# A change to a kernel

A Trainium2 kernel in raw Bass. Each change is traced through the code before it is run; then its result is given, and at the end why.

## The inputs

The reference program's inputs, by name, type and shape:

~~~text
x: float32 [16, 256, 256]
ctx_1024: float32 [16, 256, 256]
L0_attn_in_proj_w: float32 [256, 544]
L0_attn_conv_w: float32 [4, 1, 544]
L0_attn_conv_b: float32 [544]
L0_attn_theta: float32 [1, 1, 32, 8, 4]
L0_attn_decay_slopes: float32 [28]
L0_attn_anchor_slopes: float32 [4]
L0_attn_score_scale: float32 [32]
L0_attn_deriv_logits: float32 [3]
L0_attn_norm_scale: float32 [64]
L0_attn_W_re: float32 [32, 8]
L0_attn_W_im: float32 [32, 8]
L0_attn_out_proj_w: float32 [256, 256]
L0_xattn_Wq: float32 [256, 256]
L0_xattn_bq: float32 [256]
L0_xattn_Wk: float32 [256, 256]
L0_xattn_bk: float32 [256]
L0_xattn_Wv: float32 [256, 256]
L0_xattn_bv: float32 [256]
L0_xattn_Wo: float32 [256, 256]
L0_xattn_bo: float32 [256]
L0_ffn_W_Q: float32 [256, 256]
L0_ffn_W_K: float32 [256, 256]
L0_ffn_W_O: float32 [256, 256]
L0_ffn_W_inv: float32 [256, 256]
L0_ffn_V_fwd: float32 [8, 256, 64]
L0_ffn_W_fwd: float32 [8, 256, 64]
L0_ffn_U_fwd: float32 [8, 256, 64]
L0_ffn_b_fwd: float32 [8, 256]
L0_ffn_V_inv: float32 [8, 256, 64]
L0_ffn_W_inv_exp: float32 [8, 256, 64]
L0_ffn_U_inv: float32 [8, 256, 64]
L0_ffn_b_inv: float32 [8, 256]
L0_ffn_router_w1: float32 [256, 256]
L0_ffn_router_b1: float32 [256]
L0_ffn_router_w2: float32 [8, 256]
L0_ffn_router_b2: float32 [8]
L0_ffn_alpha_bi: float32 []
L0_ffn_expert_bias: float32 [8]
~~~

## The kernel

This version passes the check below. Parts that the changes do not touch are left out, as marked.

~~~python
import concourse.bass as bass
from concourse import mybir
from contextlib import ExitStack
import math
import numpy as np
F32 = mybir.dt.float32
F32R = mybir.dt.float32r
BF16 = mybir.dt.bfloat16
I32 = mybir.dt.int32
ALU = mybir.AluOpType
ACT = mybir.ActivationFunctionType
AX = mybir.AxisListType
P = 128
B, L, D = 16, 256, 256
AT_CORR, AT_TOPK, AT_WEIGHTS, AT_APPLY, AT_BACK = 2, 3, 5, 5, 7
SEQ = 2
T = SEQ * L
NCHUNK = B // SEQ
NQ = T // P
DT = D // P
# ... lines 21 to 25 left out
KEXP, R = 8, 64
NJ = 2 * KEXP * R // P
# ... lines 28 to 31 left out
WIDTHS = dict(ident=P, heads=2 * HEADS, headm=8, pos=L, rn=2, m0=2, sign=2, alpha=1, own=1, scores=6, slope=1, deriv=8,
              taps=NZ * TAPS, conv_b=NZ, theta=2 * M, y=2 * M * HD, scale=2 * M)
COLUMN = {}
C_END = 0
for _name, _width in WIDTHS.items():
# ... lines 37 to 56 stand in the diff
    return [(kind, n) for n in over for kind in kinds.split()]
LAYER_NORM = each("res", range(2)) + each("stats aggr", range(NQ))
NORM = each("norm", range(NQ))
Z_ORDER = [0, 1, 2, 3]
PE_A = Steps("pe_a", ["zs"] + each("z", Z_ORDER) + each("pe", range(2))
             + each("y", range(M)) + ["S"] + each("fe out", range(2)))
VEC_A = Steps("vec_a", [("tap", j, t) for j in Z_ORDER for t in (2, 1, 0)] + [("stap", t) for t in (2, 1, 0)]
              + ["clip", "expo", "plow", "den", "guard", "w", "wd", "flow"]
              + each("p2 g gf y", range(2)) + each("frac mom scan", range(UNITS))
              + [] + LAYER_NORM)
ACT_A = Steps("act_a", each("silu p1", range(2)) + ["zs", "exp", "phigh", "e", "ln", "f", "fhigh"]
              + each("z", Z_ORDER) + each("turns abs cos sin sq", range(UNITS)) + NORM)
POOL_A = Steps("pool_a", each("rstd", range(4)))
SPEC = ["qa", "qb", "ka", "kb", "va", "vb"]
PE_B = Steps("pe_b", each("xf cf out", range(2)) + ["ot"] + SPEC + ["corr", "wt", "wf"])
ACT_B = Steps("act_b", each("xf cf", range(2)) + ["ot"] + SPEC + ["exp", "wt"] + NORM)
# ... lines 73 to 79 stand in the diff
POOL_C = Steps("pool_c", each("rstd", range(8)))
VEC_C = Steps("vec_c", ["cum", "max", "sub", "sum", "inv", "weight", "hi", "r1", "mid", "r2", "lo"]
              + each("cw prod", range(NJ)) + LAYER_NORM)
BANK_A = {("zs",): 2, ("z", 0): 1, ("out", 0): 0, ("out", 1): 0, ("z", 1): 0, ("pe", 0): 2, ("pe", 1): 2,
          ("z", 2): 1, ("z", 3): 0, ("Y", 0): 2, ("Y", 1): 0, ("S",): 1, ("fe", 0): 1, ("fe", 1): 1}
H = P // 2
def halves(h):
    return [(0, 0), (1, 3)] if h == 0 else [(0, 1), (1, 2)]
BANK_B = {("cf", 0): 3, ("cf", 1): 4, ("xf", 0): 3, ("xf", 1): 4, ("qa",): 3, ("qb",): 4, ("ka",): 3,
          ("kb",): 4, ("va",): 3, ("vb",): 4, ("corr",): 3, ("wt",): 4, ("wf",): 3, ("ot", 0): 4,
# ... lines 90 to 92 left out
for _j in range(NJ):
# ... lines 94 to 96 left out
for _j in range(1, NJ, 2):
# ... lines 98 to 103 left out
def before(banks, i, group):
    order = list(banks)
    mine = [g for g in order if banks[g] == banks[group]]
# ... lines 107 to 110 left out
def bank_z(i, j):
    return 4 + j if is_first(i) and j >= 2 else BANK_A[("z", j)]
def staged(step):
    def run(i, *which):
        if i is not None:
            step(i, *which)
    return run
def is_first(i):
    return isinstance(i, int) and i == 0
def decoder_kernel(nc, x, ctx_in, out_proj, wq, bq, wk, bk, wv, bv, wo, bo, f_q, f_k, f_ot, f_invt, v_fwd,
                   w_fwd, u_fwd, v_inv, w_inv, u_inv, r_w1t, r_b1, r_b2, alpha, ebias,
                   consts, r_w2t, b_both, in_proj, x_t, dft, idft, expand, select, out):
    ctx = ExitStack()
    with ctx:
        def sb(name, shape, dt=F32):
            return ctx.enter_context(nc.sbuf_tensor(name, shape, dt))
        def sem(name):
            return ctx.enter_context(nc.semaphore(name))
        ctx.enter_context(nc.allow_non_contiguous_dma("small weights, once"))
        cst = sb("cst", [P, C_END])
        def column(name):
            return cst[:, COLUMN[name]]
        ident = column("ident")
        hsel = column("heads").rearrange("p (h k) -> p h k", h=2)
# ... lines 135 to 140 left out
        dl = column("deriv")
# ... lines 142 to 151 left out
        wopj = sb("wopj", [P, DT, D])
# ... lines 153 to 157 left out
        wqs, wks, wvs, wos = (sb(n, [P, DT, D]) for n in ("wqs", "wks", "wvs", "wos"))
        bsel = sb("bsel", [P, 2, P], BF16)
        brow = sb("brow", [P, 3, D], BF16)
        fdft = sb("fdft", [P, 2, L])
        fidft = sb("fidft", [P, 2, L])
        mv = sb("mv", [P, DT, 2, KEXP * R])
        mw = sb("mw", [P, DT, 2, KEXP * R])
        mr = sb("mr", [P, DT, 2, D])
        up = sb("up", [P, NJ, D])
        bp = sb("bp", [P, D])
        bp3 = sb("bp3", [P, PARTS, D], BF16)
        identb = sb("identb", [P, P], BF16)
        w2t = sb("w2t", [P, DT, 32])
        fold2 = sb("fold2", [P, H])
        negi = sb("negi", [SEQ * XH, SEQ * XH])
        rb1 = sb("rb1", [P, DT])
        rb2 = sb("rb2", [P, 2])
        acol = sb("acol", [P, 2])
        half_ = sb("half_", [P, NQ])
        eps_ = sb("eps_", [P, NQ])
        seen = sb("seen", [P, 3])
# ... lines 179 to 207 left out
        prod = sb("prod", [P, NJ, T])
        hT = prod[:, 0:4, :]
        xs_c = prod[:, 4:6, :].rearrange("p t (h d) -> p (t h) d", d=D)
        lg = sb("lg", [P, NQ * 2, KEXP])
# ... lines 212 to 215 left out
        lr = sb("lr", [P, NQ * 2, KEXP])
# ... lines 217 to 221 left out
        fq = spec[:, 0, :].rearrange("p (t n) -> p t n", t=DT)
        fk = spec[:, 1, :].rearrange("p (t n) -> p t n", t=DT)
        raw_v = [prod[:, 2 * n:2 * n + 2, :] for n in range(4)]
        raw_u = [qkv[:, 2 * n:2 * n + 2, :] for n in range(2)]
        fot = qkv[:, 5, :].rearrange("p (t n) -> p t n", t=DT)
        fit = x2t[:, 0, :].rearrange("p (t n) -> p t n", t=DT)
        frt = x2t[:, 1, :].rearrange("p (t n) -> p t n", t=DT)
        nqt = cum[:, 0, :].rearrange("p (t n) -> p t n", t=DT)
        nkt = cum[:, 1, :].rearrange("p (t n) -> p t n", t=DT)
        selraw = cs[:, :, :].rearrange("p a (b n) -> p (a b) n", n=P)
        bt = x2[:, 2, :].rearrange("p (t n) -> p t n", t=DT)
        c32t = x1[0:NS, 1, 0:16]
        spread_raw = acc[:, 0, :, :].rearrange("p a n -> p (a n)")[:, 0:SEQ * (D + P)].rearrange("p (b n) -> p b n", b=SEQ)
        bqk = cor[0:1, 0:2, :]
        borow, bvo = cor[0:1, 2, :], cor[0:1, 3, :]
        bmid = cor[0:1, 3:5, :].rearrange("p a n -> p (a n)").bitcast(BF16)[:, 0:3 * D].rearrange("p (a n) -> p a n", a=3)
        bvcol = lg[:, 0, 0:DT]
        ps = ctx.enter_context(nc.psum_tensor("ps", [P, 8, T], F32))
        for steps in (PE_A, ACT_A, VEC_A, POOL_A, PE_B, ACT_B, VEC_B, POOL_B, PE_C, ACT_C, VEC_C, POOL_C):
# ... lines 241 to 247 stand in the diff
        made, folded, zeroed = sem("made"), sem("folded"), sem("zeroed")
        parts, placed = sem("parts"), sem("placed")
        block = ctx.enter_context(nc.Block())
        def tok(ap, i):
            return ap[i * SEQ:(i + 1) * SEQ] if isinstance(i, int) else ap[bass.ds(i * SEQ, SEQ)]
        def rows(ap, i):
# ... lines 254 to 279 stand in the diff
            sp.dma_start(xt[0][:, :, :], x_t[0]).then_inc(xa_in[0], 16)
            sp.dma_start(win[:, :, :], in_proj.rearrange("(t p) n -> p t n", p=P)).then_inc(w_attn, 16)
            def load_x(i):
                if i > 1:
                    sp.wait_ge(*PE_A.at(i - 2, "zs"))
                    sp.wait_ge(*PE_A.at(i - 2, "z", 3))
                sp.dma_start(xt[i % 2][:, :, :], x_t[i]).then_inc(xa_in[i % 2], 16)
            def load_residual(i):
                if not is_first(i):
                    sp.wait_ge(*PE_B.at(i - 1, "xf", 1))
                sp.dma_start(xs_a[:, :, :], rows(x, i)).then_inc(xr_in, 16)
            def load_ctx(i):
                if not is_first(i):
                    sp.wait_ge(*PE_B.at(i - 1, "cf", 1))
                sp.dma_start(cin[:, :, :], rows(ctx_in, i)).then_inc(ctx_loaded, 16)
# ... lines 295 to 307 stand in the diff
            load_ctx(1)
            load_residual(1)
            load_residual(2)
            load_ctx(2)
            store(0, 0)
# ... lines 313 to 315 left out
            load_ctx(3)
# ... lines 317 to 321 left out
            load_ctx(4)
# ... lines 323 to 325 left out
            load_ctx(5)
            load_ctx(6)
# ... lines 328 to 334 left out
            load_ctx(7)
            store(5, 0)
            store(5, 1)
            store(6, 0)
            store(6, 1)
# ... lines 340 to 348 stand in the diff
        @block.tensor
        def _(pe):
            mm = nc.tensor.matmul
            def product(dst, lhs, rhs):
                for t in range(DT):
                    last = mm(dst, lhs(t), rhs(t), start=(t == 0), stop=(t == DT - 1))
                return last
# ... lines 356 to 365 stand in the diff
                    last = product(o[0:1, 0:D], lambda r: bvcol[:, r:r + 1], lambda r: wos[:, r, :])
                elif kind in ("nq", "nk"):
                    w = fq if kind == "nq" else fk
                    last = product(o[:, 0:D], lambda r: fit[:, r, t * P:(t + 1) * P], lambda r: w[:, r, :])
                elif kind in ("mv", "mw", "mr"):
                    br = name[1]
                    if name == ("mv", 1, 0):
                        pe.wait_ge(folded, FOLD.index(("nk", 1)) + 1)
                    lhs, rhs = {"mv": ((fq, nqt), (raw_v[0], raw_v[2])), "mw": ((fk, nkt), (raw_v[1], raw_v[3])),
                                "mr": ((fq, nqt), (frt, frt))}[kind]
                    last = product(o[:, 0:D if kind == "mr" else KEXP * R],
                                   lambda r: lhs[br][:, r, t * P:(t + 1) * P], lambda r: rhs[br][:, r, :])
                elif kind == "up":
                    u, c = raw_u[t // 4], (t % 4) * P
                    last = product(o[:, 0:D], lambda r: u[:, r, c:c + P], lambda r: fot[:, r, :])
                else:
                    last = product(o[:, 0:D], lambda r: bt[:, r, :], lambda r: fot[:, r, :])
                last.then_inc(made, 1)
            def free_a(i, *name):
# ... lines 385 to 387 left out
                kind, *n = prev
                if kind == "zs":
                    pe.wait_ge(*VEC_A.at(i, "stap", 0))
                elif kind == "z":
                    pe.wait_ge(*VEC_A.at(i, "tap", n[0], 0))
                elif kind == "S":
                    pe.wait_ge(*VEC_A.at(i, "wd"))
                else:
                    pe.wait_ge(*VEC_A.at(i, {"pe": "g", "fe": "gf", "Y": "y", "out": "res"}[kind], n[0]))
                return ps[:, BANK_A[name], :]
            def free_b(i, *name):
# ... lines 399 to 401 left out
                if prev[0] in ("corr", "out"):
                    pe.wait_ge(*VEC_B.at(i, *(prev if prev[0] == "corr" else ("res", prev[1]))))
                elif prev[0] == "ot":
                    pe.wait_ge(*VEC_B.at(i, "ot", 1))
                elif prev[0] == "wf":
                    pe.wait_ge(*VEC_B.at(i, "w3"))
# ... lines 408 to 410 left out
            def free_c(i, *name):
# ... lines 412 to 417 left out
                elif is_first(i) or bank < 5:
                    if is_first(i) and bank > 5:
# ... lines 420 to 435 left out
            def a_scores(i):
                o = free_a(i, "zs")
                pe.wait_ge(xa_in[i % 2], 16 * (i // 2) + 16)
                if is_first(i):
                    pe.wait_ge(w_small, 16)
                    pe.wait_ge(w_attn, 16)
# ... lines 442 to 446 left out
            def spread_heads(o, spread):
                for b in range(SEQ):
                    last = mm(o[:, b * L:(b + 1) * L], spread[:, b, :], pair[:, :], start=True, stop=True)
                return last
            @staged
            def a_spread(i, h):
                o = free_a(i, "pe", h)
                if is_first(i) and h == 0:
# ... lines 455 to 459 left out
            def a_project(i, j):
                o = ps[:, bank_z(i, j), :] if is_first(i) and j >= 2 else free_a(i, "z", j)
# ... lines 462 to 466 left out
            def a_sums(i, m):
                if is_first(i) and m == 0:
                    pe.wait_ge(zeroed, SHAPED)
# ... lines 470 to 474 left out
                for c in range(2):
                    for h in range(2):
                        for r in range(2):
                            src, dst = slice(r * H, (r + 1) * H), slice((r ^ h) * H, ((r ^ h) + 1) * H)
                            last = mm(ps[dst, BANK_A[("Y", r)], :], wy[src, 1 - c, m, :], sc[src, (2 * m + h) % 4, c, :],
# ... lines 480 to 494 left out
                o = free_a(i, "fe", h)
                pe.wait_ge(*VEC_A.at(i, "flow"))
                pe.wait_ge(*ACT_A.at(i, "fhigh"))
                spread_heads(o, psel[:, :, h * P:(h + 1) * P]).then_inc(*PE_A.tick("fe", h))
# ... lines 499 to 504 stand in the diff
                        last = mm(o[:, (q % 2) * D:(q % 2 + 1) * D], zc[:, 2 + t, q * P:(q + 1) * P],
                                  wopj[:, t, :], start=(t == 0), stop=(t == DT - 1))
                last.then_inc(*PE_A.tick("out", n))
# ... lines 508 to 513 stand in the diff
                    d = o[:, b * L:(b + 1) * L].rearrange("p (a h k) -> p h a k", a=2, h=2)
                    for h in range(2):
                        last = mm(d[:, h, :, :], src[:, h, b, t * P:(t + 1) * P],
                                  fdft[:, 0, :].rearrange("p (a h k) -> p h a k", a=2, h=2)[:, h, :, :], start=True, stop=True)
                last.then_inc(*PE_B.tick(name, t))
            @staged
            def b_spectrum(i, name):
                k = SPEC.index(name)
                o = free_b(i, name)
                first = 0 if name[0] == "q" else 2
                w = {"q": wqs, "k": wks, "v": wvs}[name[0]]
                pe.wait_ge(*ACT_B.at(i, "xf" if first == 0 else "cf", 1))
                biased = name in ("qa", "ka")
                for b in range(SEQ):
                    for t in range(DT):
                        c = b * L + (k % 2) * P
                        last = mm(o[:, b * D:(b + 1) * D], spec[:, first + t, c:c + P], w[:, t, :],
# ... lines 531 to 535 left out
            def b_corr(i):
                o = free_b(i, "corr")
                pe.wait_ge(*VEC_B.at(i, "cb2"))
                for part in range(2):
                    last = mm(o[0:BH, 0:L], cspec[:, part, :], fidft[:, part, :], start=(part == 0), stop=(part == 1))
                last.then_inc(*PE_B.tick("corr"))
            @staged
            def b_wt(i):
                o = free_b(i, "wt")
                pe.wait_ge(*VEC_B.at(i, "wn"))
# ... lines 546 to 550 left out
            def b_wf(i):
                o = free_b(i, "wf")
                pe.wait_ge(*ACT_B.at(i, "wt"))
                for part in range(2):
                    for h in range(2):
                        last = mm(o[:, part * BH:(part + 1) * BH], fdft[:, h, part * P:(part + 1) * P], wtt[:, h, :],
# ... lines 557 to 559 left out
            def b_back(i):
                bank = [free_b(i, "ot", r) for r in range(2)]
                pe.wait_ge(*VEC_B.at(i, "o"))
                for t in range(DT):
                    for b in range(SEQ):
                        at = slice((t * SEQ + b) * P, (t * SEQ + b + 1) * P)
                        for part in range(2):
                            for half in range(2):
                                for r in range(2):
                                    src = slice(r * H, (r + 1) * H)
# ... lines 570 to 651 left out
            def c_out(i, n):
                o = ps[:, bank_c(i)[("out", n)], :] if is_last(i) else free_c(i, "out", n)
                pe.wait_ge(*VEC_C.at(i, "prod", NJ - 1))
                if is_first(i):
                    pe.wait_ge(placed, 16 * PARTS)
                for q in range(2 * n, 2 * n + 2):
                    for j in (range(NJ - 1, NJ) if is_last(i) else range(NJ)):
# ... lines 659 to 703 left out
            a_spread(1, 1)
            a_project(1, 2)
            a_project(1, 3)
            fold(21)
            fold(22)
# ... lines 709 to 716 stand in the diff
            b_transform(0, "xf", 1)
            b_spectrum(0, "qa")
            b_spectrum(0, "qb")
            a_sums(1, 0)
            b_spectrum(0, "ka")
# ... lines 722 to 1234 left out
        def _(act):
# ... lines 1236 to 1243 left out
            act.wait_ge(chain, 2)
            A(c32t[:, 9:10], c32t[:, 8:9], ACT.Exp).then_inc(act_s, 1)
            act.wait_ge(chain, 4)
            A(dl[:, 4:7], dl[:, 0:3], ACT.Exp).then_inc(act_s, 1)
            act.wait_ge(chain, 5)
# ... lines 1249 to 1251 left out
            def fold(k):
                name, o = FOLD[k], ps[:, fold_bank(FOLD[k]), :]
                kind, t = name[0], name[-1]
                act.wait_ge(made, k + 1)
                if kind in ("mv", "mw", "mr"):
                    w = D if kind == "mr" else KEXP * R
                    dst, src = {"mv": mv, "mw": mw, "mr": mr}[kind][:, t, name[1], :], o[:, 0:w]
                elif kind == "up":
                    dst, src = up[:, t, :], o[:, 0:D]
                elif kind == "bp":
                    act.wait_ge(zeroed, 4)
                    dst, src = bp[:, :], o[:, 0:D]
                elif kind == "bo":
                    dst, src = bvo, o[0:1, 0:D]
                else:
                    dst, src = {"nq": nqt, "nk": nkt}[kind][:, t, :], o[:, 0:D]
                if name == ("up", 0):
                    act.wait_ge(ready, 2)
                if kind == "up" and t >= NJ // 2:
                    A(dst, src, ACT.Identity, scale=acol[:, 0:1]).then_inc(folded, 1)
                elif kind == "bp":
                    A(dst, src, ACT.Identity, scale=acol[:, 1:2]).then_inc(folded, 1)
                else:
                    A(dst, src, ACT.Copy).then_inc(folded, 1)
# ... lines 1276 to 1286 left out
            def a_scores(i):
                act.wait_ge(*PE_A.at(i, "zs"))
                if is_first(i):
                    act.wait_ge(ready, 1)
# ... lines 1291 to 1348 left out
            def a_squares(i, u):
                act.wait_ge(*VEC_A.at(i, "scan", u))
                m, h = divmod(u, 2)
                if m == 0:
                    dst = acc[:, h, :, :]
                    if not is_first(i):
                        act.wait_ge(*PE_A.at(i - 1, "S"))
                else:
                    dst = sq[:, h, :, :]
# ... lines 1358 to 1372 left out
            def b_transform(i, name, t):
                first = 2 if name == "cf" else 0
# ... lines 1375 to 1378 left out
                A(spec[:, first + t, :], ps[:, BANK_B[(name, t)], :], ACT.Copy).then_inc(*ACT_B.tick(name, t))
# ... lines 1380 to 1387 left out
            def b_exp(i):
                tables(EXP_LN)
                act.wait_ge(*VEC_B.at(i, "negmax"))
# ... lines 1391 to 1418 left out
            def c_logits(i):
# ... lines 1420 to 1422 left out
                A(lgT[:, :], ps[:, bank_c(i)[("logit",)], :], ACT.Identity, bias=rb2[:, 0:1]).then_inc(*ACT_C.tick("logit"))
# ... lines 1424 to 1430 left out
            def c_tile(i, j):
# ... lines 1432 to 1434 left out
                elif not is_first(i):
                    act.wait_ge(*VEC_C.at(i - 1, "prod", NJ - 2 + j))
# ... lines 1437 to 2047 left out
        def _(pool):
            G = nc.gpsimd
            for t in (rb2[:, :], bp[:, :], wcols[:, :, :], bsel[:, :, :], brow[:, :, :]):
                G.memset(t, 0.0).then_inc(zeroed, 1)
            G.memset(mask[:, :], 1.0).then_inc(zeroed, 1)
            pool.wait_ge(zeroed, 6)
            G.memset(mask[:, :].rearrange("p (s l) -> p s l", l=L)[:, :, 0:1], 0.0).then_inc(zeroed, 1)
            pool.wait_ge(w_small, 16)
            G.tensor_tensor(yraw, yraw, scale.unsqueeze(2).broadcast_to([P, 2 * M, HD]), ALU.mult).then_inc(zeroed, 1)
            pool.wait_ge(zeroed, 8)
            for c in range(2):
                for m in range(M):
                    G.tensor_tensor(wy[:, c, m, :].rearrange("p (k n) -> p k n", n=HD),
                                    yraw[:, c * M + m, :].unsqueeze(1).broadcast_to([P, H // HD, HD]),
                                    headm.unsqueeze(2).broadcast_to([P, H // HD, HD]), ALU.mult).then_inc(zeroed, 1)
            G.tensor_tensor(fold2[:, :], ident[:, 0:H], ident[:, H:P], ALU.add).then_inc(zeroed, 1)
            G.tensor_tensor(negi[:, :], ident[0:BH, BH:2 * BH], ident[0:BH, 0:BH], ALU.subtract).then_inc(zeroed, 1)
            def bias_parts():
                pool.wait_ge(ready, 2)
                pool.wait_ge(folded, len(FOLD))
                for n in range(PARTS):
                    if n:
                        pool.wait_ge(parts, 2 * n - 1)
                        G.tensor_tensor(bp[:, :], bp[:, :], bp3[:, n - 1, :], ALU.subtract).then_inc(parts, 1)
                        pool.wait_ge(parts, 2 * n)
                    G.tensor_copy(bp3[:, n, :], bp[:, :]).then_inc(parts, 1)
# ... lines 2074 to 2077 left out
            def c_rstd(i, n):
                q, sums = slice(2 * n, 2 * n + 2), rs[2]
                pool.wait_ge(*VEC_C.at(i, "aggr", 2 * n + 1))
                G.tensor_tensor(sums[:, 0, q], mvr[2][:, q, 1], eps_[:, q], ALU.add).then_inc(*POOL_C.tick("rstd", 4 * n))
# ... lines 2082 to 2087 left out
            def rstd(i, k, VEC, OWN):
                pool.wait_ge(*VEC.at(i, "aggr", NQ - 1))
                G.tensor_tensor(rs[k][:, 0, :], mvr[k][:, :, 1], eps_[:, :], ALU.add).then_inc(*OWN.tick("rstd", 0))
# ... lines 2091 to 2096 left out
            def a_accumulate(i, u):
# ... lines 2098 to 2103 left out
                G.dma_start(acc[:, h, :, :], sq[:, h, :, :], accum_op=ALU.add).then_inc(added[h], 16)
# ... lines 2105 to 2186 left out
        def _(dve):
            V = nc.vector
            TS, TT, STT = V.tensor_scalar, V.tensor_tensor, V.scalar_tensor_tensor
            count = [0]
            def link(ins):
                ins.then_inc(chain, 1)
                count[0] += 1
                dve.wait_ge(chain, count[0])
# ... lines 2195 to 2199 left out
            dve.wait_ge(w_small, 16)
            link(TS(c32t[:, 12:13], slope, -1.0, None, ALU.mult))
            link(TT(c32t[:, 8:9], slope, c32t[:, 12:13], ALU.min))
            link(V.tensor_reduce(dl[:, 3:4], dl[:, 0:3], AX.X, ALU.max))
            link(TS(dl[:, 0:3], dl[:, 0:3], dl[:, 3:4], None, ALU.subtract))
            dve.wait_ge(act_s, 1)
            link(TS(u1, e, 1.0, None, ALU.add))
            link(TS(c32t[:, 12:13], u1, 1.0, None, ALU.subtract))
            link(TS(c32t[:, 13:14], u1, 1.0, None, ALU.is_equal))
            link(TT(c32t[:, 12:13], c32t[:, 12:13], c32t[:, 13:14], ALU.add))
            link(V.reciprocal(c32t[:, 12:13], c32t[:, 12:13]))
            dve.wait_ge(act_s, 3)
            link(TT(c32t[:, 14:15], c32t[:, 11:12], c32t[:, 13:14], ALU.add))
            link(TT(c32t[:, 14:15], c32t[:, 14:15], e, ALU.mult))
            link(TT(c32t[:, 14:15], c32t[:, 14:15], c32t[:, 12:13], ALU.mult))
            link(TS(c32t[:, 15:16], slope, 0.0, None, ALU.max))
            link(TT(c32t[:, 6:7], c32t[:, 14:15], c32t[:, 15:16], ALU.add))
            link(TT(c32t[:, 12:13], c32t[:, 6:7], sgn, ALU.mult))
            link(TT(c32t[:, 13:14], c32t[:, 6:7], off, ALU.mult))
            link(TS(lt[:, :], pos[0:NS, :], c32t[:, 12:13], c32t[:, 13:14], ALU.mult, ALU.add))
            link(TS(thn, thn, 1.0 / (2.0 * math.pi), None, ALU.mult))
            dve.wait_ge(act_s, 2)
            link(V.tensor_reduce(dl[:, 3:4], dl[:, 4:7], AX.X, ALU.add))
            link(V.reciprocal(dl[:, 3:4], dl[:, 3:4]))
            link(TS(dw[:, 0:3], dl[:, 4:7], dl[:, 3:4], None, ALU.mult))
# ... lines 2225 to 2233 stand in the diff
                for r in (0, 32, 64):
# ... lines 2235 to 2241 stand in the diff
                link(TT(bias, bias, brow[0:1, :, :], ALU.subtract))
                link(V.tensor_copy(bmid, bias))
                link(V.tensor_copy(brow[32:33, :, :], bmid))
# ... lines 2245 to 2256 stand in the diff
                z = ps[:, bank_z(i, j), :].rearrange("p (b l) -> p b l", b=SEQ)
                if tap == 2:
                    dve.wait_ge(*ACT_A.at(i, "z", j))
                else:
                    dve.wait_ge(*VEC_A.at(i, "tap", j, tap + 1))
                STT(o[:, :, s:L], z[:, :, 0:L - s], cw[:, j, tap:tap + 1], o[:, :, s:L], ALU.mult, ALU.add)\
# ... lines 2263 to 2268 left out
            def a_scores(i):
                z = ps[0:NS, BANK_A[("zs",)], 0:L]
                for tap in (2, 1, 0):
# ... lines 2272 to 2276 left out
                    STT(zs[:, n:L], z[:, 0:L - n], sw[:, tap:tap + 1], zs[:, n:L], ALU.mult, ALU.add)\
                        .then_inc(*VEC_A.tick("stap", tap))
                dve.wait_ge(*VEC_A.at(i, "stap", 0))
                TS(zs[:, :], zs[:, :], sw[:, 5:6], 20.0, ALU.mult, ALU.min).then_inc(*VEC_A.tick("clip"))
                dve.wait_ge(*VEC_A.at(i, "clip"))
                STT(zs[:, :], zs[:, :], -20.0, lt[:, :], ALU.max, ALU.add).then_inc(*VEC_A.tick("expo"))
            @staged
            def a_split(i):
# ... lines 2285 to 2287 left out
                TT(pair[NS:2 * NS, :], zs[:, :], pair[0:NS, :].bitcast(F32), ALU.subtract)\
                    .then_inc(*VEC_A.tick("plow"))
            @staged
            def a_den(i):
# ... lines 2292 to 2295 left out
                V.tensor_tensor_scan(den[:, :], mask[0:NS, 1:2].broadcast_to([NS, L]), zs[:, :], 0.0, ALU.mult, ALU.add)\
                    .then_inc(*VEC_A.tick("den"))
                dve.wait_ge(*VEC_A.at(i, "den"))
                TS(den[:, :], den[:, :], 1e-4, None, ALU.max).then_inc(*VEC_A.tick("guard"))
            @staged
            def a_fraction(i, u):
                m, h = divmod(u, 2)
                dve.wait_ge(*ACT_A.at(i, "turns", u))
                STT(frac[:, u % 2, :], zc[:, h, :], thn[:, h, m:m + 1], kturn[:, u % 2, :], ALU.mult, ALU.subtract)\
# ... lines 2305 to 2328 left out
            def a_weight(i):
                dve.wait_ge(*PE_A.at(i, "S"))
                dve.wait_ge(*ACT_A.at(i, "e"))
                TT(den[:, :], ps[0:NS, BANK_A[("S",)], 0:L], den[:, :], ALU.add).then_inc(*VEC_A.tick("w"))
                dve.wait_ge(*VEC_A.at(i, "w"))
                TT(den[:, :], ps[NS:2 * NS, BANK_A[("S",)], 0:L], den[:, :], ALU.add).then_inc(*VEC_A.tick("wd"))
# ... lines 2335 to 2371 left out
            def b_fold(i, name):
                if name == "cf":
                    dve.wait_ge(ctx_loaded, 16 * i + 16)
                    TT(ch[:, 1, :, :], ch[:, 0, :, :], ch[:, 1, :, :], ALU.subtract).then_inc(*VEC_B.tick("fold", 0))
                    dve.wait_ge(*VEC_B.at(i, "fold", 0))
                    STT(ch[:, 0, :, :], ch[:, 0, :, :], 2.0, ch[:, 1, :, :], ALU.mult, ALU.subtract).then_inc(*VEC_B.tick("fold", 1))
                else:
                    x = x1[:, :, :].rearrange("p (b h) d -> p h b d", h=2)
                    dve.wait_ge(*ACT_A.at(i, "norm", NQ - 1))
                    TT(xh[:, 0, :, :], x[:, 0, :, :], x[:, 1, :, :], ALU.add).then_inc(*VEC_B.tick("fold", 2))
                    TT(xh[:, 1, :, :], x[:, 0, :, :], x[:, 1, :, :], ALU.subtract).then_inc(*VEC_B.tick("fold", 3))
# ... lines 2383 to 2390 left out
            def b_heads(i):
# ... lines 2392 to 2396 left out
                STT(cspec[:, 0, :], bb_, m0, aa, ALU.mult, ALU.add).then_inc(*VEC_B.tick("ca"))
                TT(cspec[:, 2, :], ba, ab, ALU.subtract).then_inc(*VEC_B.tick("cb0"))
                TS(cspec[:, 3, :], bb_, m1, None, ALU.mult).then_inc(*VEC_B.tick("cb1"))
# ... lines 2400 to 2403 left out
            def b_topk(i):
                c, top = cor[:, 0, :], sm[:, 0:8]
                above, equal, order = cor[:, 1, :], cor[:, 2, :], cor[:, 3, :]
                dve.wait_ge(*PE_B.at(i, "corr"))
                TS(c, ps[0:BH, BANK_B[("corr",)], 0:L], 1.0 / XD, None, ALU.mult).then_inc(*VEC_B.tick("corr"))
                dve.wait_ge(*VEC_B.at(i, "corr"))
                V.tensor_copy(sm[:, 12:13], cor[:, 0, 0:1])
                V.max(top, c).then_inc(*VEC_B.tick("top"))
                dve.wait_ge(*VEC_B.at(i, "top"))
                TS(sm[:, 8:9], sm[:, 0:1], -1.0, None, ALU.mult).then_inc(*VEC_B.tick("negmax"))
                kth = sm[:, TOPK - 1:TOPK]
                TS(above, c, kth, None, ALU.is_gt, ALU.add, accum_out=sm[:, 9:10]).then_inc(*VEC_B.tick("above"))
                TS(equal, c, kth, None, ALU.is_equal).then_inc(*VEC_B.tick("equal"))
                dve.wait_ge(*VEC_B.at(i, "equal"))
                V.tensor_tensor_scan(order, mask[0:BH, 1:2].broadcast_to([BH, L]), equal, 0.0, ALU.mult, ALU.add)\
                    .then_inc(*VEC_B.tick("order"))
                dve.wait_ge(*VEC_B.at(i, "order"))
                TS(order, order, sm[:, 9:10], float(TOPK), ALU.add, ALU.is_le).then_inc(*VEC_B.tick("first"))
                dve.wait_ge(*VEC_B.at(i, "first"))
                TT(order, order, equal, ALU.mult).then_inc(*VEC_B.tick("also"))
                dve.wait_ge(*VEC_B.at(i, "also"))
                TT(above, above, order, ALU.add).then_inc(*VEC_B.tick("keep"))
            @staged
            def b_weight(i):
                above = cor[:, 1, :]
                dve.wait_ge(*VEC_B.at(i, "keep"))
                dve.wait_ge(*ACT_B.at(i, "exp"))
                STT(cor[:, 2, :], cor[:, 4, :], 1.0, above, ALU.mult, ALU.mult, accum_out=sm[:, 10:11])\
                    .then_inc(*VEC_B.tick("weight"))
                dve.wait_ge(*VEC_B.at(i, "weight"))
                V.reciprocal(sm[:, 11:12], sm[:, 10:11]).then_inc(*VEC_B.tick("inv"))
                dve.wait_ge(*VEC_B.at(i, "inv"))
                TS(cor[:, 0, :], cor[:, 2, :], sm[:, 11:12], None, ALU.mult).then_inc(*VEC_B.tick("wn"))
            @staged
            def b_apply(i):
                dve.wait_ge(*PE_B.at(i, "wf"))
                wa, wb = (ps[:, BANK_B[("wf",)], n * BH:(n + 1) * BH] for n in range(2))
                V.tensor_copy(wspec[:, 0, :], wa).then_inc(*VEC_B.tick("ws", 0))
                TS(wspec[:, 1, :], wb, m0, None, ALU.mult).then_inc(*VEC_B.tick("ws", 1))
                TS(wspec[:, 2, :], wb, m0, -1.0, ALU.mult, ALU.mult).then_inc(*VEC_B.tick("ws", 2))
                TS(cspec[:, 2, :], wb, m1, None, ALU.mult).then_inc(*VEC_B.tick("w3a"))
                dve.wait_ge(*VEC_B.at(i, "w3a"))
                STT(wspec[:, 3, :], wa, m0, cspec[:, 2, :], ALU.mult, ALU.add).then_inc(*VEC_B.tick("w3"))
            @staged
            def b_mix(i):
                dve.wait_ge(*VEC_B.at(i, "w3"))
# ... lines 2450 to 2455 left out
                dve.wait_ge(*VEC_B.at(i, "ob"))
                s4 = spec[:, :, :].rearrange("p (a b) t -> p a b t", b=2)
                TT(qkv[:, 0:2, :], s4[:, :, 0, :], s4[:, :, 1, :], ALU.add).then_inc(*VEC_B.tick("o"))
            @staged
            def b_back(i):
# ... lines 2461 to 2463 left out
                TT(whole[:, :, :, 0, :], even, odd, ALU.add).then_inc(*VEC_B.tick("ot", 0))
                TT(whole[:, :, :, 1, :], even, odd, ALU.subtract).then_inc(*VEC_B.tick("ot", 1))
# ... lines 2466 to 2475 left out
            def c_cum(i):
                dve.wait_ge(*ACT_C.at(i, "xT", 1))
                if not is_first(i):
                    dve.wait_ge(*PE_C.at(i - 1, "c", NJ - 1))
# ... lines 2480 to 2492 left out
            def c_normalise(i):
                n = NQ * 2
                dve.wait_ge(*ACT_C.at(i, "exp"))
                V.tensor_reduce(ls[:, 1, :], lg[:, :, :], AX.X, ALU.add).then_inc(*VEC_C.tick("sum"))
                dve.wait_ge(*VEC_C.at(i, "sum"))
                V.reciprocal(ls[:, 1, :], ls[:, 1, :]).then_inc(*VEC_C.tick("inv"))
                dve.wait_ge(*VEC_C.at(i, "inv"))
                TT(lg[:, :, :], lg[:, :, :], ls[:, 1, :].unsqueeze(2).broadcast_to([P, n, KEXP]), ALU.mult)\
                    .then_inc(*VEC_C.tick("weight"))
            @staged
            def c_split(i):
                w = lg[:, :, :].rearrange("p (q b) k -> p q (b k)", b=2)
                rest = lr[:, :, :].rearrange("p (q b) k -> p q (b k)", b=2)
# ... lines 2506 to 2508 left out
                def copies(ap, n):
                    return ap.unsqueeze(2).broadcast_to([P, NQ, n, 2 * KEXP])
                dve.wait_ge(*VEC_C.at(i, "weight"))
                if not is_first(i):
# ... lines 2513 to 2515 left out
                TT(rest, w, hi, ALU.subtract).then_inc(*VEC_C.tick("r1"))
                dve.wait_ge(*VEC_C.at(i, "r1"))
                V.tensor_copy(pairs[:, :, :, 1, :], copies(rest, 3)).then_inc(*VEC_C.tick("mid"))
                dve.wait_ge(*VEC_C.at(i, "mid"))
                TT(rest, rest, mid, ALU.subtract).then_inc(*VEC_C.tick("r2"))
                dve.wait_ge(*VEC_C.at(i, "r2"))
                V.tensor_copy(lows, copies(rest, 2)).then_inc(*VEC_C.tick("lo"))
# ... lines 2523 to 2528 left out
            def c_prod(i, j):
                dve.wait_ge(*VEC_C.at(i, "cw", j))
                dve.wait_ge(*PE_C.at(i, "x", j))
                if j == 4 and not is_first(i):
# ... lines 2533 to 2536 left out
            def c_residual(i, n):
                dve.wait_ge(*PE_C.at(i, "out", n))
                for q in range(2):
                    o = x2[:, 2 * n + q, :]
                    ins = STT(o, ps[:, bank_c(i)[("out", n)], q * D:(q + 1) * D], rn[:, q:q + 1], o, ALU.mult, ALU.add)
# ... lines 2542 to 2544 left out
                V.tensor_copy(seen[:, 2:3], st[2][:, 2 * n, 0:1])
                for q in range(2 * n, 2 * n + 2):
                    V.bn_aggr(mvr[2][:, q, :], st[2][:, q, :]).then_inc(*VEC_C.tick("aggr", q))
            a_scores(0)
            a_conv(0, 0)
# ... lines 2550 to 2555 stand in the diff
            a_poly(0, 1)
            a_moments(0, 0)
            a_fraction(0, 2)
            a_scan(0, 0)
# ... lines 2560 to 2572 left out
            a_scan(0, 4)
            a_moments(0, 5)
            a_fraction(0, 7)
            a_scan(0, 5)
            a_moments(0, 6)
            a_scan(0, 6)
            a_moments(0, 7)
            a_scan(0, 7)
            biases()
            a_weight(0)
            b_fold(0, "cf")
            a_factor(0)
            a_heads(0, 0)
            a_heads(0, 1)
            a_scores(1)
            a_residual(0, 0)
            a_residual(0, 1)
# ... lines 2590 to 2595 left out
            a_fraction(1, 1)
            a_poly(1, 0)
            a_poly(1, 1)
            a_moments(1, 0)
            a_fraction(1, 2)
            a_scan(1, 0)
            a_moments(1, 1)
            a_fraction(1, 3)
            a_scan(1, 1)
            a_conv(1, 2)
            a_conv(1, 3)
            a_moments(1, 2)
            a_fraction(1, 4)
            a_scan(1, 2)
            a_moments(1, 3)
# ... lines 2611 to 3125 left out
def arrangement():
    first = np.arange(H)
    return np.concatenate([first, 3 * H + first, H + np.arange(P), np.arange(D, 2 * D)])
def packed(given):
# ... lines 3130 to 3139 left out
    put("heads", heads.reshape(P, -1))
    anchored = p % HEADS >= HEADS - ANCHORS
    put("sign", np.stack([np.where(anchored, -1.0, 1.0), np.where(anchored, 0.0, -(L - 1.0))], 1))
    put("alpha", (p % (2 * KEXP) < KEXP)[:, None])
# ... lines 3144 to 3148 left out
    conv_w, conv_b = given.pop("L0_attn_conv_w")[:, 0, :], given.pop("L0_attn_conv_b")
    scores = np.concatenate([conv_w[:, 2 * D:], conv_b[None, 2 * D:], given.pop("L0_attn_score_scale").reshape(1, -1)])
    slopes = np.concatenate([given.pop("L0_attn_decay_slopes").reshape(-1), given.pop("L0_attn_anchor_slopes").reshape(-1)])
    put("scores", np.tile(scores.T, (P // HEADS, 1)))
    put("slope", np.tile(slopes, P // HEADS)[:, None])
    put("deriv", np.pad(given.pop("L0_attn_deriv_logits").reshape(1, 3), ((0, 0), (0, 5))))
    place = arrangement()
    put("taps", conv_w[:, place].reshape(TAPS, NZ, P).transpose(2, 1, 0).reshape(P, -1))
    put("conv_b", conv_b[place].reshape(NZ, P).T)
    angles = given.pop("L0_attn_theta").reshape(D, M)
    put("theta", angles[place[0:D]].reshape(2, P, M).transpose(1, 0, 2).reshape(P, -1))
    y = np.stack([given.pop("L0_attn_W_re").reshape(HD, M * HD), given.pop("L0_attn_W_im").reshape(HD, M * HD)], 1)
    put("y", np.tile(y.reshape(HD, -1), (P // HD, 1)))
    norm = given.pop("L0_attn_norm_scale").reshape(2, HD, M).transpose(1, 0, 2)
    put("scale", np.tile(norm.reshape(HD, -1), (P // HD, 1)))
    columns = given.pop("L0_attn_in_proj_w")
# ... lines 3165 to 3170 stand in the diff
def shape_constants():
    p = np.arange(P)
    order = np.concatenate([np.arange(0, P, 2), np.arange(1, P, 2)])
    t, f = np.arange(L)[:, None], order[None, :]
    ang = 2.0 * np.pi * ((t * f) % L) / L
    fwd = np.concatenate([np.cos(ang), np.sin(ang)], 1)
    fwd[:, P] = (-1.0) ** np.arange(L)
    scale = np.where(order == 0, 1.0, 2.0)[:, None] / L
    inv = np.stack([fwd[:, 0:P].T * scale, fwd[:, P:].T * scale])
    e = np.zeros((P, SEQ, D), np.float32)
    s = np.zeros((P, NJ, P), np.float32)
# ... lines 3182 to 3184 left out
    for j in range(NJ):
        for low, high in ((0, 32), (96, 112)):
            s[low:high, j, :] = np.arange(low, high)[:, None] % (2 * KEXP) == 2 * j + p[None, :] // R
    return {"dft": fwd.astype(np.float32), "idft": inv.astype(np.float32), "expand": e, "select": s}
_INS = ['x', 'ctx_1024', 'L0_attn_in_proj_w', 'L0_attn_conv_w', 'L0_attn_conv_b', 'L0_attn_theta',
# ... lines 3190 to 3196 left out
def kernel(**inputs):
# ... lines 3198 to 3201 left out
    given = {name: np.ascontiguousarray(inputs[name]) for name in _INS}
    given['L0_ffn_alpha_bi'] = given['L0_ffn_alpha_bi'].reshape(1)
    given.update(packed(given))
    given.update(shape_constants())
    for name, a in given.items():
        arrays[f"in_{name}_dram"] = a
        args.append(nc.dram_tensor(f"in_{name}_dram", a.shape, mybir.dt.from_np(a.dtype), kind="ExternalInput").ap())
    args.append(nc.dram_tensor("out_0_dram", (B, L, D), F32, kind="ExternalOutput").ap())
# ... lines 3210 to 3212 left out
~~~

## The check

Each version is built for the chip and then run in the instruction-level simulator with its race detector on. The run must end, and the outputs must be finite and agree with the reference within bounds. A version can fail by a data race, a semaphore race, a deadlock, NaN or inf, wrong values, a read of memory that it has not written, or a refusal by the build. The simulator fills memory that was never written with NaN and refuses most reads of bytes that still belong to an earlier tile.

## Change 1, to the kernel above

~~~diff
--- before.py
+++ after.py
@@ -37,20 +37,26 @@
     COLUMN[_name] = slice(C_END, C_END + _width)
     C_END += _width
 class Steps:
-    def __init__(self, prefix, names):
+    def __init__(self, prefix, names, chains=()):
         self.prefix, self.order = prefix, {}
+        self.chain = {kind: chain.split()[0] for chain in chains for kind in chain.split()[1:]}
         for n in names:
             kind, *which = n if isinstance(n, tuple) else (n,)
-            self.order.setdefault(kind, []).append(tuple(which))
+            kind, which = self.place(kind, which)
+            self.order.setdefault(kind, []).append(which)
+    def place(self, kind, which):
+        return (self.chain[kind], (kind, *which)) if kind in self.chain else (kind, tuple(which))
     def semaphores(self, sem):
         self.sem = {kind: sem(f"{self.prefix}_{kind}") for kind in self.order}
         self.next = dict.fromkeys(self.order, 0)
     def tick(self, kind, *which):
+        kind, which = self.place(kind, which)
         order = self.order[kind]
         assert order[self.next[kind] % len(order)] == which, (self.prefix, kind, which)
         self.next[kind] += 1
         return self.sem[kind], 1
     def at(self, i, kind, *which):
+        kind, which = self.place(kind, which)
         order = self.order[kind]
         return self.sem[kind], i * len(order) + order.index(which) + 1
 def each(kinds, over):
@@ -73,7 +79,8 @@
 POOL_B = Steps("pool_b", each("rstd", range(4)))
 VEC_B = Steps("vec_b", each("fold", range(4)) + each("ot", range(2)) + each("pr", range(3)) + ["heads", "ca", "cb0", "cb1", "cb2", "corr", "top", "negmax",
                         "above", "equal", "order", "first", "also", "keep", "weight", "inv", "wn",
-                        ("ws", 0), ("ws", 1), ("ws", 2), "w3a", "w3", "oa", "ob", "o"] + LAYER_NORM)
+                        ("ws", 0), ("ws", 1), ("ws", 2), "w3a", "w3", "oa", "ob", "o"] + LAYER_NORM,
+              ("topk corr top negmax above equal order first also keep weight inv wn", "spread ws w3a w3", "mix oa ob o"))
 PE_C = Steps("pe_c", each("xT out", range(2)) + each("h", range(4)) + ["logit", "lt", "wT"] + each("w c x", range(NJ))
              + each("last", range(NJ - 1)))
 ACT_C = Steps("act_c", each("xT", range(2)) + each("h", range(4)) + ["logit", "exp", "wT"] + each("c", range(NJ)) + NORM)
@@ -241,7 +248,7 @@
             steps.semaphores(sem)
         xr_in, ctx_loaded, stored = (sem(n) for n in ("xr_in", "ctx_loaded", "stored"))
         xa_in = [sem(f"xa_in{n}") for n in range(2)]
-        w_small, w_attn, w_x, w_raw = (sem(n) for n in ("w_small", "w_attn", "w_x", "w_raw"))
+        w_small, w_attn = (sem(n) for n in ("w_small", "w_attn"))
         w_spread, act_s, chain = (sem(n) for n in ("w_spread", "act_s", "chain"))
         added = [sem(f"pool_a_add{h}") for h in range(2)]
         ready = sem("ready")
@@ -254,26 +261,28 @@
             return tok(ap, i).rearrange("b (h p) d -> p (b h) d", p=P)
         def bb(ap, shape):
             return ap.broadcast_to(shape)
-        LOADS_X, LOADS_RAW = [], []
-        for dst, src in ((wqs, wq), (wks, wk), (wvs, wv), (wos, wo)):
-            LOADS_X += [(dst[:, :, :], src.rearrange("(t p) n -> p t n", p=P))]
-        LOADS_X += [(wopj[:, :, :], out_proj.rearrange("(t p) n -> p t n", p=P)),
-                    (fdft[:, :, :], dft.rearrange("(t p) n -> p t n", p=P)),
-                    (fidft[:, :, :], idft.rearrange("t p n -> p t n")),
-                    (borow, bo.rearrange("(a n) -> a n", a=1)), (bvcol, bv.rearrange("(t p) -> p t", p=P))]
-        for n, src in enumerate((bq, bk)):
-            LOADS_X += [(bqk[:, n, :], src.rearrange("(a n) -> a n", a=1))]
-        for dst, src in ((fq, f_q), (fk, f_k), (fot, f_ot), (fit, f_invt), (frt, r_w1t),
-                         (w2t[:, :, :], r_w2t), (bt, b_both)):
-            LOADS_RAW += [(dst, src.rearrange("(t p) n -> p t n", p=P))]
-        for dst, src in list(zip(raw_v, (v_fwd, w_fwd, w_inv, v_inv))) + list(zip(raw_u, (u_fwd, u_inv))):
-            for t in range(DT):
-                LOADS_RAW += [(dst[:, t, :].rearrange("p (k r) -> p k r", k=KEXP),
-                               src[:, t * P:(t + 1) * P, :].rearrange("k p r -> p k r"))]
-        LOADS_RAW += [(selraw, select), (rb1[:, :], r_b1.rearrange("(t p) -> p t", p=P)),
-                      (rb2[0:KEXP, 0:1], r_b2.rearrange("(p a) -> p a", a=1)), (rb2[32:32 + KEXP, 0:1], r_b2.rearrange("(p a) -> p a", a=1)),
-                      (rb2[0:KEXP, 1:2], ebias.rearrange("(p a) -> p a", a=1)), (rb2[32:32 + KEXP, 1:2], ebias.rearrange("(p a) -> p a", a=1)),
-                      (acol[:, 0:1], alpha.rearrange("(a n) -> a n", a=1).broadcast_to([P, 1]))]
+        def table(ap):
+            return ap.rearrange("(t p) n -> p t n", p=P)
+        def row(ap):
+            return ap.rearrange("(a n) -> a n", a=1)
+        LOADS = {
+            "turn": [(fq, table(f_q)), (fit, table(f_invt)), (fk, table(f_k))],
+            "v": [(raw_v[0], table(v_fwd)), (raw_v[2], table(w_inv))],
+            "w": [(raw_v[1], table(w_fwd)), (raw_v[3], table(v_inv))],
+            "r": [(frt, table(r_w1t)), (w2t[:, :, :], table(r_w2t))],
+            "u": [(fot, table(f_ot)), (raw_u[0], table(u_fwd)), (raw_u[1], table(u_inv)), (bt, table(b_both)),
+                  (acol[:, 0:1], row(alpha).broadcast_to([P, 1]))],
+            "out": [(wopj[:, :, :], table(out_proj)), (wos[:, :, :], table(wo)), (bvcol, bv.rearrange("(t p) -> p t", p=P))],
+            "x": [(fdft[:, :, :], table(dft)), (wks[:, :, :], table(wk)), (wvs[:, :, :], table(wv)),
+                  (wqs[:, :, :], table(wq)), (fidft[:, :, :], idft.rearrange("t p n -> p t n"))],
+            "rest": [(borow, row(bo)), (bqk[:, 0, :], row(bq)), (bqk[:, 1, :], row(bk)), (selraw, select),
+                     (rb1[:, :], r_b1.rearrange("(t p) -> p t", p=P))]
+                    + [(rb2[n:n + KEXP, c:c + 1], src.rearrange("(p a) -> p a", a=1))
+                       for c, src in ((0, r_b2), (1, ebias)) for n in (0, 32)],
+        }
+        loaded_w = {part: sem(f"w_{part}") for part in LOADS}
+        def all_of(part):
+            return loaded_w[part], 16 * len(LOADS[part])
         @block.sync
         def _(sp):
             sp.dma_start(cst[:, :], consts).then_inc(w_small, 16)
@@ -295,13 +304,21 @@
             def store(i, n):
                 sp.wait_ge(*ACT_C.at(i, "norm", 2 * n + 1))
                 sp.dma_start(rows(out, i)[:, 2 * n:2 * n + 2, :], xs_c[:, 2 * n:2 * n + 2, :]).then_inc(stored, 16)
+            def load_weights(part):
+                if part == "rest":
+                    sp.wait_ge(zeroed, 5)
+                for dst, src in LOADS[part]:
+                    sp.dma_start(dst, src).then_inc(loaded_w[part], 16)
+            load_weights("turn")
+            load_weights("v")
+            load_weights("w")
+            load_weights("r")
+            load_weights("u")
+            load_ctx(0)
+            load_weights("out")
+            load_weights("x")
             load_residual(0)
-            for dst, src in LOADS_X:
-                sp.dma_start(dst, src).then_inc(w_x, 16)
-            load_ctx(0)
-            sp.wait_ge(zeroed, 5)
-            for dst, src in LOADS_RAW:
-                sp.dma_start(dst, src).then_inc(w_raw, 16)
+            load_weights("rest")
             load_x(1)
             load_x(2)
             load_x(3)
@@ -340,9 +357,10 @@
             store(7, 0)
             store(7, 1)
             sp.wait_ge(stored, 32 * NCHUNK)
-        FOLD = ([("bo", 0)] + [(m, t) for m in ("nq", "nk") for t in range(DT)]
+        FOLD = ([(m, t) for m in ("nq", "nk") for t in range(DT)]
                 + [(m, br, t) for m in ("mv", "mw", "mr") for br in range(2) for t in range(DT)]
-                + [("up", j) for j in range(NJ)] + [("bp", 0)])
+                + [("up", j) for j in range(NJ)] + [("bp", 0), ("bo", 0)])
+        FOLD_PART = {"nq": "turn", "nk": "turn", "mv": "v", "mw": "w", "mr": "r", "up": "u", "bp": "u", "bo": "out"}
         FOLD_BANKS = 3
         def fold_bank(name):
             return 3 + FOLD.index(name) % FOLD_BANKS
@@ -356,10 +374,8 @@
             def fold(k):
                 name, o = FOLD[k], ps[:, fold_bank(FOLD[k]), :]
                 kind, t = name[0], name[-1]
-                if k == 0:
-                    pe.wait_ge(w_x, 16 * len(LOADS_X))
-                if k == 1:
-                    pe.wait_ge(w_raw, 16 * len(LOADS_RAW))
+                if k == 0 or FOLD_PART[kind] != FOLD_PART[FOLD[k - 1][0]]:
+                    pe.wait_ge(*all_of(FOLD_PART[kind]))
                 if k >= FOLD_BANKS:
                     pe.wait_ge(folded, k - FOLD_BANKS + 1)
                 if kind == "bo":
@@ -499,6 +515,8 @@
             @staged
             def a_out(i, n):
                 pe.wait_ge(*VEC_A.at(i, "y", 1))
+                if is_first(i) and n == 0:
+                    pe.wait_ge(*all_of("out"))
                 o = free_a(i, "out", n)
                 for q in range(2 * n, 2 * n + 2):
                     for t in range(DT):
@@ -508,6 +526,10 @@
             @staged
             def b_transform(i, name, t):
                 src = ch if name == "cf" else xh
+                if is_first(i) and name == "cf" and t == 0:
+                    pe.wait_ge(folded, len(FOLD))
+                    pe.wait_ge(ready, 3)
+                    pe.wait_ge(*all_of("x"))
                 pe.wait_ge(*VEC_B.at(i, "fold", 1 if name == "cf" else 3))
                 o = free_b(i, name, t)
                 for b in range(SEQ):
@@ -709,8 +731,6 @@
             fold(23)
             fold(24)
             fold(25)
-            pe.wait_ge(folded, len(FOLD))
-            pe.wait_ge(ready, 2)
             b_transform(0, "cf", 0)
             b_transform(0, "cf", 1)
             b_transform(0, "xf", 0)
@@ -2225,9 +2245,16 @@
             link(TS(dw[:, 2:3], dw[:, 2:3], -1.0, None, ALU.mult))
             dve.wait_ge(zeroed, 7)
             V.memset(dw[:, 3:4], 0.0).then_inc(ready, 1)
+            def alphas():
+                dve.wait_ge(*all_of("u"))
+                link(V.memset(acol[:, 1:2], 1.0))
+                link(TS(dl[:, 0:1], column("alpha"), -1.0, 1.0, ALU.mult, ALU.add))
+                link(TS(dl[:, 1:2], acol[:, 0:1], 1.0, None, ALU.subtract))
+                link(TT(dl[:, 2:3], dl[:, 0:1], dl[:, 1:2], ALU.mult))
+                link(TT(acol[:, 1:2], acol[:, 1:2], dl[:, 2:3], ALU.add))
+                V.memset(seen[:, 0:1], 0.0).then_inc(ready, 1)
             def biases():
-                dve.wait_ge(w_x, 16 * len(LOADS_X))
-                dve.wait_ge(w_raw, 16 * len(LOADS_RAW))
+                dve.wait_ge(*all_of("rest"))
                 dve.wait_ge(zeroed, 5)
                 link(V.tensor_copy(sel[:, :, :], selraw))
                 link(V.tensor_copy(identb[:, :], ident))
@@ -2235,7 +2262,7 @@
                     V.memset(bsel[r:r + 1, 0, 0:1], 1.0)
                     link(V.memset(bsel[r:r + 1, 1, :], 1.0))
                 link(TS(bqk, bqk, float(L), None, ALU.mult))
-                dve.wait_ge(folded, 1)
+                dve.wait_ge(folded, len(FOLD))
                 link(TT(borow, borow, bvo, ALU.add))
                 bias = cor[0:1, 0:3, :]
                 link(V.tensor_copy(brow[0:1, :, :], bias))
@@ -2245,12 +2272,7 @@
                 link(TT(bias, bias, bmid, ALU.subtract))
                 link(V.tensor_copy(brow[64:65, :, :], bias))
                 link(TT(rb2[:, 0:1], rb2[:, 0:1], rb2[:, 1:2], ALU.add))
-                link(V.memset(acol[:, 1:2], 1.0))
-                link(TS(dl[:, 0:1], column("alpha"), -1.0, 1.0, ALU.mult, ALU.add))
-                link(TS(dl[:, 1:2], acol[:, 0:1], 1.0, None, ALU.subtract))
-                link(TT(dl[:, 2:3], dl[:, 0:1], dl[:, 1:2], ALU.mult))
-                link(TT(acol[:, 1:2], acol[:, 1:2], dl[:, 2:3], ALU.add))
-                V.memset(seen[:, :], 0.0).then_inc(ready, 1)
+                V.memset(seen[:, 1:3], 0.0).then_inc(ready, 1)
             def a_tap(i, j, tap):
                 s = TAPS - 1 - tap
                 o = zc[:, j, :].rearrange("p (b l) -> p b l", b=SEQ)
@@ -2550,6 +2572,7 @@
             a_split(0)
             a_den(0)
             a_conv(0, 1)
+            alphas()
             a_fraction(0, 0)
             a_fraction(0, 1)
             a_poly(0, 0)
@@ -3165,6 +3188,9 @@
     x = given["x"].reshape(NCHUNK, SEQ, L, DT, P).transpose(0, 4, 3, 1, 2).reshape(NCHUNK, P, DT, T)
     for name in ("L0_ffn_W_O", "L0_ffn_W_inv", "L0_ffn_router_w1"):
         given[name] = np.ascontiguousarray(given[name].T)
+    for name in ("V_fwd", "W_fwd", "U_fwd", "V_inv", "W_inv_exp", "U_inv"):
+        experts = given[f"L0_ffn_{name}"]
+        given[f"L0_ffn_{name}"] = np.ascontiguousarray(experts.transpose(1, 0, 2).reshape(D, KEXP * R))
     w2 = np.pad(given.pop("L0_ffn_router_w2").T, ((0, 0), (0, 32 - KEXP)))
     b_both = np.tile(np.concatenate([given.pop("L0_ffn_b_fwd"), given.pop("L0_ffn_b_inv")]).T, (1, P // (2 * KEXP)))
     return {"consts": c, "r_w2t": np.ascontiguousarray(w2), "b_both": np.ascontiguousarray(b_both), "in_proj": np.concatenate([columns[:, place], columns[:, 2 * D:]], 1), "x_t": np.ascontiguousarray(x)}
~~~

### Trace

1. The diff, in order:
   - `Steps` gains `chains` and `place`, so several kinds share one semaphore.
   - `VEC_B` gets three chains: topk, spread, mix.
   - `w_x` and `w_raw` go; eight `w_<part>` semaphores come with `LOADS` and `all_of`. The expert tables are loaded flat as `[P, DT, 512]`.
   - SP issues turn, v, w, r, u, ctx 0, out, x, residual 0, rest; the `zeroed` wait moves to "rest".
   - `FOLD` moves `("bo", 0)` from index 0 to the end, and banks rotate by one over 3, 4, 5.
   - PE `fold` waits per part. `a_out` waits on "out". `b_transform` takes the waits `folded`, `ready` 3 and "x".
   - DVE gains `alphas()` (acol, dl, `seen[:, 0:1]`, ready 2). `biases()` waits on "rest" and on `folded, len(FOLD)`, and raises ready to 3.
   - The host transposes the six expert tables.

2. Do the chains break a count? "topk" holds 12 entries. `TS(above...)` then `TS(equal...)` tick 4 and 5 of the chain, in the order of `b_topk`. For chunk 0, `at(0, "negmax")` is 3; for chunk 3, it is 3·12+3 = 39; for chunk 7, it is 87. `wn` at chunk 7 is 96. All increments come from VectorE, whose queue the Trainium skill gives as strict FIFO. "spread" is ws 0, ws 1, ws 2, w3a, w3, the order in `b_apply`; its w3 is 5 for chunk 0. "mix" is oa, ob, o. The `tick` assertion uses the same placed tuples. Semaphores fall by 11+2+2 = 15 and rise by 8-2 = 6. This closes.

3. Are the flat loads the right shape? `raw_v[n]` is `prod[:, 2n:2n+2, :]`, so `[128, 2, 512]`. `v_fwd` becomes `[256, 512]` after `transpose(1, 0, 2).reshape(D, KEXP * R)`, and `table` gives `[128, 2, 512]`. Element (t, p, k·64+r) equals the old `src[k, t*P+p, r]`. `raw_v[2]` still receives w_inv and `raw_v[3]` v_inv, matching the old zip. The values agree.

4. Do the part waits cover the fold operands? nq reads fit and fq; nk reads fit and fk: "turn". mv reads raw_v[0] and raw_v[2]: "v". mw reads raw_v[1] and raw_v[3]: "w". mr reads frt: "r". up reads raw_u and fot, bp reads bt: "u", with 5 DMAs and a target of 80. bo reads bvcol and wos: "out", target 48. Each wait is for the full sum of a part, which is the only value that the Trainium skill lets a DMA count mean (page "DMA: Bandwidth & Descriptors"). No operand is left uncovered.

5. Is `ready` still consistent? The increments are dw memset (1), `alphas` (2), `biases` (3). ACT waits for 2 before `("up", 0)` and reads acol, which `alphas` writes after "u" has landed and through linked steps. Pool's `bias_parts` waits for 2 and for folded 26 and touches bp and bp3, not the outputs of `biases`. PE waits for 3 before `b_transform(0, "cf", 0)`. The acol memset covers column 1 and the DMA column 0. This holds.

6. The bo move: FOLD has 4 + 12 + 8 + 2 = 26 entries, indices 0 to 25. Index 0 is now `("nq", 0)` in bank 3; index 25 is `("bo", 0)` in bank 3+25%3 = 4. ACT copies it to `bvo`, and `folded` reaches 26 only then. `biases()` adds `bvo` to `borow`, so it must follow fold 25, and the line `dve.wait_ge(folded, len(FOLD))` makes it wait for 26 where it used to wait for 1.

7. Question: can PE reach fold(25) while DVE stands in `biases()`? The printed DVE order is `a_scan(0, 7)`, `biases()`, `a_weight(0)`, `b_fold(0, "cf")`, `a_factor(0)`, `a_heads(0, 0)`, `a_heads(0, 1)`, `a_scores(1)`, and later `a_poly(1, 0)`. The printed PE order is `a_spread(1, 1)`, `a_project(1, 2)`, `a_project(1, 3)`, fold(21) to fold(25), with chunk 1 steps ahead of the last five folds.

8. `a_spread(1, 1)` calls `free_a(1, "pe", 1)`. Bank 2 in BANK_A order holds zs, pe 0, pe 1, Y 0, so the preceding group is pe 0 of the same chunk. The branch for pe gives `pe.wait_ge(*VEC_A.at(1, "g", 0))`. Two g ticks exist per chunk, so this needs chunk 1's first. That comes from chunk 1's VectorE polynomial step, `a_poly(1, 0)`, printed after `biases()`. The matmul there also reads `pair`, which needs `a_scores(1)` and its split first, likewise after `biases()`.

9. A second link: `a_project(1, 3)` calls `free_a(1, "z", 3)`. Bank 0 holds out 0, out 1, z 1, z 3, Y 1, so the predecessor is z 1. The wait is `VEC_A.at(1, "tap", 1, 0)`. With 12 taps per chunk in `Z_ORDER` and taps 2, 1, 0, that value is 12+6 = 18, also a chunk 1 tick.

10. Could left-out lines place these chunk 1 steps ahead of `biases()`? Between `a_scan(0, 0)` and `a_scan(0, 4)` 13 lines are left out. The `tick` assertion forbids chunk 1 ticks of a kind before chunk 0's are complete, and `a_scores(1)` is printed after `biases()`. The g of chunk 1 is tied to `a_poly(1, 0)`, printed later still. The body of `free_a`'s lookup is partly left out, but for these two links the predecessors, pe 0 and z 1, are of the same chunk.

11. The cycle, with numbers: DVE waits in `biases()` for folded ≥ 26. PE has issued at most folds 0 to 20 before `a_spread(1, 1)`, so folded is at most 21. PE waits there for chunk 1's g, which DVE issues only after `biases()`. ACT cannot raise folded without `made`. Nothing else increments folded. The old code asked only for folded 1, met by fold(0) early.

12. The other new waits: `alphas()` needs only "u", and SP issues it with no wait between turn and u, so it does not block. `load_weights("rest")` waits for zeroed 5, which Pool reaches on its own. Neither is part of the cycle.

13. Weighing: the chains, loads, alpha split and ready counts close. The circular wait DVE → folded 26 → PE fold 25 → `a_spread(1, 1)` → DVE is present on every schedule, since both queues run in order. The forecast is a hang in chunk 0's biases, before any output is stored.

Verdict before the run: it deadlocks (chance of passing: 4 in 100).

### Result

The version deadlocked.

~~~text
DeadlockException: Deadlock detected!
simulate(): machine quiescent with 20 timeline(s) still parked — deadlock:
  core 0 I-298: parked on SemWait { wait: SyncWait { sync_type: semaphore, id: 131, ant_name: Some("vec_a_wd"), wait_mode: sem_ge_imm, wait_value: Some(1), wait_reg: None }, receive_overhead_ns: 12 }
  core 0 I-3611: parked on SemWait { wait: SyncWait { sync_type: semaphore, id: 131, ant_name: Some("vec_a_wd"), wait_mode: sem_ge_imm, wait_value: Some(1), wait_reg: None }, receive_overhead_ns: 8 }
  core 0 I-5434: parked on SemWait { wait: SyncWait { sync_type: semaphore, id: 142, ant_name: Some("vec_a_aggr"), wait_mode: sem_ge_imm, wait_value: Some(4), wait_reg: None }, receive_overhead_ns: 35 }
  core 0 I-5984: parked on SemWait { wait: SyncWait { sync_type: semaphore, id: 232, ant_name: Some("folded"), wait_mode: sem_ge_imm, wait_value: Some(26), wait_reg: None }, receive_overhead_ns: 7 }
[cut]
~~~

## Trying a fix

Steps 7 to 11 found this cycle. I-5984 waits for `folded` 26; I-298 and I-3611 wait for `vec_a_wd` 1 from `a_weight(0)`, behind `biases()`. The message is cut. `bvo` must be folded early: only index 0 keeps the passing order without guessing at left-out lines.

~~~diff
--- before.py
+++ after.py
@@ -358,7 +358,7 @@
             store(7, 1)
             sp.wait_ge(stored, 32 * NCHUNK)
-        FOLD = ([(m, t) for m in ("nq", "nk") for t in range(DT)]
+        FOLD = ([("bo", 0)] + [(m, t) for m in ("nq", "nk") for t in range(DT)]
                 + [(m, br, t) for m in ("mv", "mw", "mr") for br in range(2) for t in range(DT)]
-                + [("up", j) for j in range(NJ)] + [("bp", 0), ("bo", 0)])
+                + [("up", j) for j in range(NJ)] + [("bp", 0)])
         FOLD_PART = {"nq": "turn", "nk": "turn", "mv": "v", "mw": "w", "mr": "r", "up": "u", "bp": "u", "bo": "out"}
         FOLD_BANKS = 3
@@ -2263,5 +2263,5 @@
                     link(V.memset(bsel[r:r + 1, 1, :], 1.0))
                 link(TS(bqk, bqk, float(L), None, ALU.mult))
-                dve.wait_ge(folded, len(FOLD))
+                dve.wait_ge(folded, 1)
                 link(TT(borow, borow, bvo, ALU.add))
                 bias = cor[0:1, 0:3, :]
~~~

Fold 0 now writes `bvo` and needs only part "out", 48, which SP issues without a blocking wait. `folded` 1 then frees `biases()` as in the passing kernel, and fold indices and banks match it. ACT's later increments follow the counted one. The price is that the other folds queue behind "out". The remaining risk is a second fault in the split loads, the shared chain semaphores or `ready` 3, which the deadlock hid. Chance of passing: 88 in 100.

The patched version passed the check.

The run confirms that fold 0 with `folded` 1 breaks the cycle; no chip ran the patched version. The patch cures the fault and gives up the late place of `("bo", 0)`: every other fold now queues behind part "out". "Steps 7 to 11 found this cycle" goes too far: steps 8 and 9 name g and tap waits, not `wd`. "`bvo` must be folded early" and "only index 0" are not proven; moving the `biases()` call later may also mend it, but would rest on left-out lines.

## Why change 1 failed

PE reaches fold 25 only after work that needs chunk 0's `wd`. Bank 1 holds z 0, z 2, S, fe 0, fe 1, so `free_a(0, "fe", 0)` takes the branch `pe.wait_ge(*VEC_A.at(i, "wd"))`, and VectorE issues that step behind `biases()`. The message names no engine, and the PE calls that place the fe group ahead of fold 25 are left out, so PE's exact stop is inferred. The cycle does not hang on it: the printed `a_spread(1, 1)` stands ahead of `fold(25)` and reads `pair`, which for chunk 1 needs `a_scores(1)`, also behind `biases()`. Before the change, bo at index 0 and `folded, 1` protected these lines.

The rule is in the code: a wait must not precede, on its own queue, work that its increment depends on. The Trainium skill lists unsatisfiable waits as a cause of hangs, so a chip would hang too (not run).

The trace in hindsight. The forecast of a deadlock was right, and the wait in `biases()` for folded 26 ahead of work that PE needs was found in steps 6, 7 and 11. Step 11 is likely false in "PE waits there for chunk 1's g": the message has `vec_a_wd` at 1 parked, and no g wait is among its printed lines, so PE likely stopped earlier, at chunk 0's fe group. The links of steps 8 and 9 are in the code, but were likely not the first stop. Step 10 rested in part on left-out lines; the result settles that none of them frees `wd` before `biases()`. The patched version keeps `biases()` where it was, so its pass does not test the links of steps 8 and 9. It does bear out that the loads, chains and `ready` counts pass the check together.

To carry over. When a wait is raised from an early item to the last of a list, list what the producer must pass before that last item, and check that none of it needs work issued behind the wait on the waiter's own in-order queue, starting with the same chunk's next step.
